# A change to a kernel

A Trainium2 kernel in raw Bass. Each change is traced through the code before it is run; then its result is given, and at the end why.

## The inputs

From the reference program:

~~~python
kernel_name = 'mk_flamingo_gated_d1_seqx_r4_5f5b74'
~~~

The reference program's inputs, by name, type and shape:

~~~text
x: float32 [4, 512, 512]
ctx_2048: float32 [4, 1024, 512]
g_xattn: float32 [1]
g_ffn: float32 [1]
L0_xattn_Wq: float32 [512, 512]
L0_xattn_bq: float32 [512]
L0_xattn_Wkv: float32 [512, 1024]
L0_xattn_bkv: float32 [1024]
L0_xattn_Wp: float32 [512, 512]
L0_xattn_bp: float32 [512]
L0_ffn_w1: float32 [2048, 512]
L0_ffn_b1: float32 [2048]
L0_ffn_ln_g: float32 [2048]
L0_ffn_ln_b: float32 [2048]
L0_ffn_w2: float32 [512, 2048]
L0_ffn_b2: float32 [512]
~~~

## The kernel

This version passes the check below. Parts that the changes do not touch are left out, as marked.

~~~python
from contextlib import ExitStack
import numpy as np
import concourse.bass as bass
from concourse import mybir
F32 = mybir.dt.float32
BF16 = mybir.dt.bfloat16
FP16 = mybir.dt.float16
ALU = mybir.AluOpType
ACT = mybir.ActivationFunctionType
AX_X = mybir.AxisListType.X
RADD = bass.bass_isa.ReduceOp.add
RMAX = bass.bass_isa.ReduceOp.max
P = 128
C = 512
CT = C // P
H = 16
D = C // H
ROWS = 4 * 512
KEYS = 4 * 1024
QT = ROWS // P
KT = KEYS // P
INNER = 2048
IT = INNER // P
EPS = 1e-5
QK_SCALE = float(np.float32(1.0) / np.float32(np.sqrt(D)))
ROUND = 1.5 * 2.0 ** 23
UP16 = 1024.0
UP16S = 1536.0
UNITS = H * QT
CHUNK = 1024
NCH = KEYS // CHUNK
STEPS = UNITS * NCH
BLK = CHUNK // P
def ds(start, size):
    return bass.ds(start, size)
def after(eng, sem, value):
    if not isinstance(value, int) or value > 0:
        eng.wait_ge(sem, value)
def pipelined(eng, total, unroll, lag, step):
    edge = -(-lag // unroll)
    for r in range(edge):
        for s in range(unroll):
            step(r * unroll + s, s)
    with eng.Fori(edge * unroll, total - unroll + 1, unroll) as g:
        for s in range(unroll):
            step(g + s, s)
    for r in range(edge):
        for s in range(unroll):
            step(total + r * unroll + s, s)
def live(g, total):
    return not isinstance(g, int) or 0 <= g < total
def unit_of(g):
    return g >> 2 if isinstance(g, int) else (g >> 2) & (UNITS - 1)
def heads(ap):
    return ap.rearrange("p (h d) -> p h d", d=D)
def per_head(ap):
    return ap.unsqueeze(2).to_broadcast([P, H, D])
class Core:
    def __init__(self, nc, stack, stage):
        self.nc, self.stack, self.stage = nc, stack, stage
    def sb(self, name, shape, dt):
        return self.stack.enter_context(self.nc.sbuf_tensor(f"{self.stage}_{name}", shape, dt))
    def ps(self, name, shape, dt):
        return self.stack.enter_context(self.nc.psum_tensor(f"{self.stage}_{name}", shape, dt))
    def sem(self, name):
        return self.stack.enter_context(self.nc.semaphore(f"{self.stage}_{name}"))
def keep_alloc(c):
    return {
        "ident32": c.sb("ident32", [P, P], F32),
        "identb": c.sb("identb", [P, P], BF16),
# ... lines 71 to 79 left out
def project_queries(nc, t, kept, next_loads):
    with ExitStack() as stack:
# ... lines 82 to 89 left out
        q_int = [c.sb(f"q_int{i}", [P, C], BF16) for i in range(2)]
        q_stage = c.sb("q_stage", [P, H // 4, ROWS], BF16)
        small = c.sb("small", [P, 3, H], F32)
        stats = c.sb("stats", [P, 6], F32)
        mv = c.sb("mv", [P, 2, 2], F32)
        sd = c.sb("sd", [P, 2], F32)
        rstd = c.sb("rstd", [P, 2], F32)
        eps = c.sb("eps", [P, 1], F32)
        w_in = [[c.sb(f"w{w}_in{i}", [P, C], F32) for i in range(2)] for w in (1, 2)]
        w_abs = [c.sb(f"w_abs{i}", [P, C], BF16) for i in range(2)]
        sums = c.sb("sums", [P, 2, QT], F32)
        total = c.sb("total", [P, 2], F32)
        total_all = c.sb("total_all", [P, 2], F32)
        ps_in = [c.ps(f"ps_in{i}", [P, CT, P], F32) for i in range(2)]
        ps_q = [c.ps(f"ps_q{i}", [P, C], F32) for i in range(2)]
        ps_t = [c.ps(f"ps_t{i}", [P, CT, P], BF16) for i in range(2)]
        q_weights_in = c.sem("q_weights_in")
        x_loaded = [c.sem(f"x_loaded{i}") for i in range(2)]
        w_loaded = [c.sem(f"w_loaded{i}") for i in range(2)]
        w_summed = c.sem("w_summed")
        q_stored = c.sem("q_stored")
        const = c.sem("const")
        ident_math = c.sem("ident_math")
        stats_ready = c.sem("stats_ready")
        rstd_ready = c.sem("rstd_ready")
        var_ready = c.sem("var_ready")
        sd_ready = c.sem("sd_ready")
        xn_ready = c.sem("xn_ready")
        x_turned = c.sem("x_turned")
        x_kept = c.sem("x_kept")
        q_ready = c.sem("q_ready")
        q_math = c.sem("q_math")
        qint_ready = c.sem("qint_ready")
        q_turned = c.sem("q_turned")
        q_kept = c.sem("q_kept")
        total_ready = c.sem("total_ready")
        total_all_ready = c.sem("total_all_ready")
        w_math = c.sem("w_math")
        x_tiles = t["x"].rearrange("b (i p) c -> p (b i) c", p=P)
        w_pieces = [t["L0_ffn_w1"].rearrange("(i p) c -> p i c", p=P),
                    t["L0_ffn_w2"].rearrange("o (j c) -> (o j) c", c=C).rearrange("(i p) c -> p i c", p=P)]
        QPER = 6
        with nc.Block() as block:
            @block.sync
            def _(sp):
                for i in range(2):
                    sp.dma_start(x_in[i][:, :], x_tiles[:, i, :]).then_inc(x_loaded[i], 16)
                sp.dma_start(wq[:, :, :], t["L0_xattn_Wq"].rearrange("(k p) n -> p k n", p=P)).then_inc(q_weights_in, 16)
                sp.dma_start(bq[:, :], t["L0_xattn_bq"].partition_broadcast(P)).then_inc(q_weights_in, 16)
                for i in range(2):
                    for w in range(2):
                        sp.dma_start(w_in[w][i][:, :], w_pieces[w][:, i, :]).then_inc(w_loaded[i], 16)
                with sp.Fori(2, QT - 1, 2) as g:
                    for s in range(2):
                        sp.wait_ge(xn_ready, g + (s - 1))
                        sp.dma_start(x_in[s][:, :], x_tiles[:, ds(g + s, 1), :]).then_inc(x_loaded[s], 16)
                        sp.wait_ge(w_summed, 2 * (g + (s - 1)))
                        for w in range(2):
                            sp.dma_start(w_in[w][s][:, :], w_pieces[w][:, ds(g + s, 1), :]).then_inc(w_loaded[s], 16)
                for buffer, source, sem in next_loads:
                    sp.dma_start(buffer, source).then_inc(sem, 16)
                sp.wait_ge(q_stored, 16 * 4 * (H // 4))
            @block.tensor
            def _(pe):
                pe.wait_ge(const, 1)
                pe.wait_ge(q_weights_in, 32)
                def step(g, s):
                    if live(g - 1, QT):
                        r = (s - 1) % 2
                        after(pe, xn_ready, g)
                        after(pe, x_kept, g - 2)
                        for k in range(CT):
                            last = pe.transpose(ps_in[r][:, k, :], norm[r][:, k * P:(k + 1) * P], kept["ident32"][:, :])
                        last.then_inc(x_turned, 1)
                    if live(g - 2, QT):
                        after(pe, x_kept, g - 1)
                        after(pe, q_math, QPER * (g - 4) + 1)
                        for k in range(CT):
                            last = pe.matmul(ps_q[s][:, :], inT[s][:, k, :], wq[:, k, :], start=(k == 0), stop=(k == CT - 1))
                        last.then_inc(q_ready, 1)
                    if live(g - 4, QT):
                        after(pe, qint_ready, g - 3)
                        after(pe, q_kept, g - 5)
                        for k in range(CT):
                            last = pe.transpose(ps_t[s][:, k, :], q_int[s][:, k * P:(k + 1) * P], kept["identb"][:, :])
                        last.then_inc(q_turned, 1)
                pipelined(pe, QT, 2, 6, step)
            @block.scalar
            def _(act):
                act.wait_ge(const, 2)
                def step(g, s):
                    if live(g, QT):
                        after(act, var_ready, g + 1)
                        after(act, xn_ready, g - 1)
                        act.activation(sd[:, s:s + 1], mv[:, s, 1:2], ACT.Sqrt, bias=eps[:, 0:1]).then_inc(sd_ready, 1)
                    if live(g, QT):
                        act.wait_ge(w_loaded[s], 16 * (g - s) + 32)
                        after(act, w_summed, 2 * g)
                    if live(g - 1, QT):
                        r = (s - 1) % 2
                        after(act, x_turned, g)
                        after(act, q_ready, g - 2)
                        act.copy(inT[r][:, :, :], ps_in[r][:, :, :]).then_inc(x_kept, 1)
                    if live(g, QT):
                        for w in range(2):
                            act.activation(w_abs[w][:, :], w_in[w][s][:, :], ACT.Abs,
                                           accum_out=sums[:, w, ds(g, 1)]).then_inc(w_summed, 1)
                    if live(g - 5, QT):
                        r = (s - 5) % 2
                        after(act, q_turned, g - 4)
                        act.copy(q_stage[:, :, ds((g - 5) * P, P)], ps_t[r][:, 0:CT, :]).then_inc(q_kept, 1)
                pipelined(act, QT, 2, 6, step)
            @block.gpsimd
            def _(pool):
                pool.memset(kept["ident32"][:, :], 0.0).then_inc(ident_math, 1)
                pool.wait_ge(ident_math, 1)
                pool.affine_select(out=kept["ident32"][:, :], in_=kept["ident32"][:, :], compare_op=ALU.not_equal,
                                   fill=1.0, base=0, pattern=[[-1, P]], channel_multiplier=1).then_inc(ident_math, 1)
                pool.wait_ge(ident_math, 2)
                pool.tensor_copy(kept["identb"][:, :], kept["ident32"][:, :])
                pool.tensor_copy(kept["ident16"][:, :], kept["ident32"][:, :]).then_inc(const, 1)
                for i in range(4):
                    pool.wait_ge(q_kept, (i + 1) * QT // 4)
                    part = slice(i * ROWS // 4, (i + 1) * ROWS // 4)
                    for g in range(H // 4):
                        pool.dma_start(t["q_ints"][4 * g:4 * g + 4, :, part].rearrange("h d r -> (h d) r"),
                                       q_stage[:, g, part]).then_inc(q_stored, 16)
                pool.wait_ge(total_ready, 1)
                pool.partition_all_reduce(total_all[:, :], total[:, :], P, RADD).then_inc(total_all_ready, 1)
            @block.vector
            def _(dve):
                dve.wait_ge(const, 1)
                dve.memset(eps[:, :], EPS).then_inc(const, 1)
                sq_tiles = kept["sq"][:, :].rearrange("p (h i) -> p h i", i=QT)
                def step(g, s):
                    if live(g, QT):
                        dve.wait_ge(x_loaded[s], 8 * (g - s) + 16)
                        after(dve, var_ready, g)
                        after(dve, xn_ready, g - 1)
                        dve.bn_stats(stats[:, :], x_in[s][:, :]).then_inc(stats_ready, 1)
                    if live(g - 1, QT):
                        after(dve, sd_ready, g)
# ... lines 232 to 234 left out
                    if live(g, QT):
                        if isinstance(g, int) and g == 0:
                            dve.wait_ge(stats_ready, 1)
                        dve.bn_aggr(mv[:, s, :], stats[:, :]).then_inc(var_ready, 1)
# ... lines 239 to 275 left out
def tiles_and_pieces(t):
    return (t["ctx_2048"].rearrange("b (i p) c -> p (b i) c", p=P),
            t["L0_ffn_w1"].rearrange("(i p) c -> p i c", p=P),
            t["L0_ffn_w2"].rearrange("(i p) (j c) -> p i j c", p=P, c=C))
def project_keys_values(nc, t, kept, wkv, bkv, weights_in, ctx_in, ctx_loaded, w_in, w_loaded):
    with ExitStack() as stack:
# ... lines 282 to 294 left out
        GRP = 8
# ... lines 296 to 326 left out
        UNROLL = 8
        NPER = 9
        with nc.Block() as block:
            @block.sync
            def _(sp):
                def step(g, s):
                    if live(g, KT) and live(g - 2, KT):
                        after(sp, ctx_turned, g - 1)
                        sp.dma_start(ctx_in[s % 2][:, :], ctx_tiles[:, ds(g, 1), :]).then_inc(ctx_loaded[s % 2], 16)
                        piece = w2_pieces[:, ds((g - s) >> 3, 1), s // 2, :] if s % 2 else w1_pieces[:, ds(g >> 1, 1), :]
                        after(sp, tern_ready, g - 1)
                        sp.dma_start(w_in[s % 2][:, :], piece).then_inc(w_loaded[s % 2], 16)
                    if s % 2 and live(g - 4, KT):
                        after(sp, parts_kept, 2 * (g - 3))
                        sp.dma_start(t["k_parts"][:, :, ds((g - 5) * P, 2 * P)].rearrange("h p r -> p h r"),
                                     k_stage[(s - 4) % 4 // 2][:, :, :]).then_inc(k_stored[(s - 4) % 4 // 2], 16)
                pipelined(sp, KT, UNROLL, 5, step)
                for i in range(KT // GRP):
                    sp.wait_ge(v_int_ready, (i + 1) * GRP)
                    sp.dma_start(t["v_ints"][:, :, i * GRP * D:(i + 1) * GRP * D].rearrange("h p k -> p h k"),
                                 v_int[i % 2][:, :, :, :].rearrange("p h k d -> p h (k d)")).then_inc(v_stored[i % 2], 16)
                for i in range(2):
                    sp.wait_ge(k_stored[i], 16 * KT // 4)
                    sp.wait_ge(v_stored[i], 16 * KT // GRP // 2)
            @block.tensor
            def _(pe):
                pe.wait_ge(weights_in, 32)
                def step(g, s):
                    if live(g, KT):
                        pe.wait_ge(ctx_loaded[s % 2], 8 * (g - s % 2) + 16)
                        after(pe, ctx_kept, g - 1)
                        for k in range(CT):
                            last = pe.transpose(ps_in[s % 2][:, k, :], ctx_in[s % 2][:, k * P:(k + 1) * P], kept["ident32"][:, :])
                        last.then_inc(ctx_turned, 1)
                    if live(g - 2, KT):
                        after(pe, tern_ready, g - 1)
                        after(pe, w_kept, g - 3)
                        for k in range(CT):
                            last = pe.transpose(ps_w[s % 2][:, k, :], tern[s % 2][:, k * P:(k + 1) * P], kept["identb"][:, :])
                        last.then_inc(w_turned, 1)
                    if live(g - 1, KT):
                        r = (s - 1) % 2
                        after(pe, ctx_kept, g)
                        after(pe, kv_math, NPER * (g - 2) + 1 if live(g - 2, KT) else 0)
                        for k in range(CT):
                            last = pe.matmul(ps_k[:, :], inT[r][:, k, :], wkv[:, k, 0:C], start=(k == 0), stop=(k == CT - 1))
                        last.then_inc(k_ready, 1)
                        after(pe, kv_math, NPER * (g - 2) + 4 if live(g - 2, KT) else 0)
                        for k in range(CT):
                            last = pe.matmul(ps_v[:, :], inT[r][:, k, :], wkv[:, k, C:2 * C], start=(k == 0), stop=(k == CT - 1))
                        last.then_inc(v_ready, 1)
                    if live(g - 3, KT):
                        r = (s - 3) % 2
                        after(pe, parts_ready, g - 2)
                        for half in range(2):
                            after(pe, parts_kept, 2 * (g - 4) + half + 1 if live(g - 4, KT) else 0)
                            for h in range(half * H // 2, (half + 1) * H // 2):
                                last = pe.transpose(ps_t[half][0:3 * D, h % (H // 2), :],
                                                    parts[r][:, h, :, :].rearrange("p a d -> p (a d)"), kept["identb"][:, :])
                            last.then_inc(parts_turned, 1)
                pipelined(pe, KT, UNROLL, 4, step)
            @block.scalar
            def _(act):
                def step(g, s):
                    if live(g, KT):
                        after(act, ctx_turned, g + 1)
                        after(act, v_ready, g - 1)
                        act.copy(inT[s % 2][:, :, :], ps_in[s % 2][:, :, :]).then_inc(ctx_kept, 1)
                    if live(g - 4, KT):
                        r = (s - 4) % 4
                        if r % 2 == 0 and live(g - 8, KT):
                            after(act, k_stored[r // 2], 4 * (g - r) - 16)
                        for half in range(2):
                            after(act, parts_turned, 2 * (g - 4) + half + 1)
                            act.copy(k_stage[r // 2][:, half * H // 2:(half + 1) * H // 2, (r % 2) * P:(r % 2 + 1) * P],
                                     ps_t[half][0:3 * D, :, :]).then_inc(parts_kept, 1)
                    if live(g - 2, KT):
                        r = (s - 2) % UNROLL
                        after(act, w_turned, g - 1)
                        if r % 2:
                            act.copy(kept["w2T"][:, r // 2 * CT:(r // 2 + 1) * CT, ds((g - 2 - r) * (P // UNROLL), P)],
                                     ps_w[s % 2][:, :, :]).then_inc(w_kept, 1)
                        else:
                            act.copy(kept["w1T"][:, :, ds((g - 2) * (P // 2), P)], ps_w[s % 2][:, :, :]).then_inc(w_kept, 1)
                    if live(g - 2, KT):
                        r = (s - 2) % 2
                        after(act, kv_math, NPER * (g - 1))
                        after(act, parts_turned, 2 * (g - 3) if live(g - 3, KT) else 0)
                        act.copy(parts[r][:, :, 0, :], heads(kq[r][:, :])).then_inc(hi_ready, 1)
                        after(act, rest_ready, g - 1)
                        act.copy(parts[r][:, :, 1, :], heads(rest[r][:, :])).then_inc(mid_ready, 1)
                pipelined(act, KT, UNROLL, 4, step)
            @block.gpsimd
            def _(pool):
                def step(g, s):
                    if live(g - 2, KT):
                        r = (s - 2) % 2
                        after(pool, hi_ready, g - 1)
                        after(pool, parts_ready, g - 3)
                        pool.tensor_tensor(heads(rest[r][:, :]), heads(kq[r][:, :]), parts[r][:, :, 0, :],
                                           ALU.subtract).then_inc(rest_ready, 1)
                        after(pool, mid_ready, g - 1)
                        pool.tensor_tensor(parts[r][:, :, 2, :], heads(rest[r][:, :]), parts[r][:, :, 1, :],
                                           ALU.subtract).then_inc(parts_ready, 1)
                pipelined(pool, KT, UNROLL, 4, step)
                pool.wait_ge(v_mag, 1)
                pool.partition_all_reduce(v_top[:, :], v_max[:, :], P, RMAX).then_inc(v_max_all, 1)
                pool.wait_ge(v_math, 3)
                for i in range(KT // GRP // 2, KT // GRP):
                    block_ = v_raw[:, i * GRP:(i + 1) * GRP, :]
                    pool.tensor_tensor(block_, block_, v_inv[:, :].unsqueeze(1).to_broadcast([P, GRP, C]), ALU.mult).then_inc(v_norm, 1)
# ... lines 438 to 498 left out
def attend(nc, t, kept, o_sum, den):
    with ExitStack() as stack:
# ... lines 501 to 534 left out
        PER_HEAD = QT * NCH
        X_LAG, T_LAG, E_LAG, V_LAG, O_LAG = 1, 7, 8, 9, 13
        UNROLL = 16
        BY_ACT = (1, 3, 5, 7, 9, 11, 14)
        def kept_inc(r):
            mine = [i for i in range(UNROLL) if (i in BY_ACT) == (r in BY_ACT)]
            return 1 if r != mine[-1] else UNROLL - len(mine) + 1
        def wait_kept(eng, g, r):
            done = sum(kept_inc(i) for i in range(r + 1) if (i in BY_ACT) == (r in BY_ACT))
            after(eng, kept_act if r in BY_ACT else kept_dve, g + (done - r))
        with nc.Block() as block:
            @block.sync
            def _(sp):
                def load(h, s):
                    after(sp, scores_ready, PER_HEAD * (h - 1) + 1 if not isinstance(h, int) or h else 0)
                    sp.dma_start(k_head[:, s * KEYS:(s + 1) * KEYS],
                                 t["k_parts"][ds(h, 1), :, :].rearrange("a p r -> p (a r)")).then_inc(head_loaded, 16)
                    for part in range(3):
                        sp.dma_start(q_head[part * D:(part + 1) * D, s * ROWS:(s + 1) * ROWS],
                                     t["q_ints"][ds(h, 1), :, :].rearrange("a p r -> p (a r)")).then_inc(head_loaded, 16)
                def load_values(h, u):
                    after(sp, pv_ready, NCH * (h * QT - 1 + u))
                    sp.dma_start(v_unit[u][:, :], t["v_ints"][ds(h, 1), :, :].rearrange("a p k -> p (a k)")).then_inc(v_loaded[u], 16)
                load(0, 0)
                load_values(0, 0)
                sp.dma_start(v_unit[1][:, :], t["v_ints"][0, :, :]).then_inc(v_loaded[1], 16)
                load(1, 1)
                with sp.Fori(1, H - 2, 2) as h:
                    for s in range(2):
                        load(h + (s + 1), s)
                        for u in range(2):
                            load_values(h + s, u)
                for u in range(2):
                    load_values(H - 1, u)
            @block.tensor
            def _(pe):
                at_unit, at_head = [0], [0]
                def step(g, s):
                    if live(g, STEPS):
                        if s == 0:
                            pe.wait_ge(head_loaded, ((g >> 6) + 1) * 64)
                            at_head[0] = pe.snap(((g >> 6) & 1) * KEYS) if not isinstance(g, int) else ((g >> 6) & 1) * KEYS
                        if s % NCH == 0:
                            at_unit[0] = pe.snap(((g >> 2) & 31) * P) if not isinstance(g, int) else ((g >> 2) & 31) * P
                        after(pe, scaled_ready, g - 1)
                        for j in range(CHUNK // 512):
                            last = pe.matmul(scores[s % 2][:, j * 512:(j + 1) * 512], q_head[:, ds(at_unit[0], P)],
                                             k_head[:, ds(at_head[0] + ((s % NCH) * CHUNK + j * 512), 512)],
                                             start=True, stop=True)
                        last.then_inc(scores_ready, 1)
                    if live(g - V_LAG, STEPS):
                        wait_kept(pe, g - V_LAG, (s - V_LAG) % UNROLL)
                    if live(g - T_LAG, STEPS):
                        r = (s - T_LAG) % 8
                        after(pe, upped_ready, g - T_LAG + 1)
                        for j in range(BLK):
                            at = (r % NCH) * CHUNK + j * P
                            last = pe.transpose(turned[r % 2][:, j, :], upped[r // NCH][:, at:at + P], kept["ident16"][:, :])
                        last.then_inc(turned_ready, 1)
                    if live(g - V_LAG, STEPS):
                        r = (s - V_LAG) % 8
                        if r % NCH == 0:
                            after(pe, o_kept, g - V_LAG - NCH)
                            pe.wait_ge(v_loaded[r // NCH], (((g - V_LAG) >> 6) + 1) * 16)
                        for j in range(BLK):
                            at = ((r % NCH) * BLK + j) * D
                            last = pe.matmul(ps_o[r // NCH][:, 0:D], probsT[r % 4][:, j, :], v_unit[r // NCH][:, at:at + D],
                                             start=(r % NCH == 0 and j == 0), stop=(r % NCH == NCH - 1 and j == BLK - 1))
                        last.then_inc(pv_ready, 1)
                pipelined(pe, STEPS, UNROLL, O_LAG, step)
            @block.vector
            def _(dve):
                dve.memset(c255[:, :], 255.0).then_inc(const, 1)
                at_unit = [0]
                def step(g, s):
                    r = (s - E_LAG) % UNROLL
                    if r not in BY_ACT and live(g - E_LAG, STEPS):
                        after(dve, turned_ready, g - E_LAG + 1)
                        dve.tensor_scalar(probsT[r % 4][:, :, :], turned[r % 2][:, :, :], -UP16, None,
                                          ALU.add).then_inc(kept_dve, kept_inc(r))
                    if s % NCH == 0 and live(g - 1, STEPS):
                        u = (s - 1) % 8 // NCH
                        after(dve, scaled_ready, g)
                        dve.tensor_reduce(bias_row[:, u:u + 1], bias[:, u * NCH:(u + 1) * NCH], AX_X,
                                          ALU.min).then_inc(row_ready, 1)
                    if live(g, STEPS):
                        if s % NCH == 0:
                            at_unit[0] = g >> 2 if isinstance(g, int) else dve.snap(unit_of(g))
                        dve.wait_ge(scores_ready, g + 1)
                        after(dve, exp_ready, g - 3)
                        dve.tensor_scalar(scaled[s % 4][:, :], scores[s % 2][:, :], kept["nsq"][:, ds(at_unit[0], 1)], None,
                                          ALU.mult, ALU.min, accum_out=bias[:, s % 8:s % 8 + 1]).then_inc(scaled_ready, 1)
                    if s % NCH == O_LAG % NCH and live(g - O_LAG, STEPS):
                        dve.wait_ge(pv_ready, g - O_LAG + NCH)
                        unit = unit_of(g - O_LAG)
                        dve.tensor_copy(o_sum[:, ds((unit & (QT - 1)) * C + (unit >> 4 & (H - 1)) * D, D)],
                                        ps_o[(s - O_LAG) % 8 // NCH][:, 0:D]).then_inc(o_kept, NCH)
                pipelined(dve, STEPS, UNROLL, O_LAG, step)
                dve.wait_ge(den_ready, UNITS)
                dve.tensor_reduce(den[:, :], den_parts[:, :].rearrange("p (u c) -> p u c", c=NCH), AX_X, ALU.add)
            @block.scalar
            def _(act):
                def step(g, s):
                    r = (s - E_LAG) % UNROLL
                    if r in BY_ACT and live(g - E_LAG, STEPS):
                        after(act, turned_ready, g - E_LAG + 1)
                        act.activation(probsT[r % 4][:, :, :], turned[r % 2][:, :, :], ACT.Copy,
                                       bias=-UP16).then_inc(kept_act, kept_inc(r))
                    if live(g - X_LAG, STEPS):
                        r = (s - X_LAG) % 8
                        u = r // NCH
                        after(act, scaled_ready, g - X_LAG + 1)
                        after(act, upped_ready, g - X_LAG - 7)
                        act.activation(expo[u][:, (r % NCH) * CHUNK:(r % NCH + 1) * CHUNK], scaled[r % 4][:, :], ACT.Exp,
                                       bias=bias[:, r:r + 1], scale=-1.0, accum_out=sums[:, r:r + 1]).then_inc(exp_ready, 1)
                        if r % NCH == NCH - 1:
                            act.wait_ge(row_ready, ((g - X_LAG) >> 2) + 1)
                            act.activation(fac[:, u * NCH:(u + 1) * NCH], bias[:, u * NCH:(u + 1) * NCH], ACT.Exp,
                                           bias=bias_row[:, u:u + 1], scale=-1.0).then_inc(fac_ready, 1)
                pipelined(act, STEPS, UNROLL, O_LAG, step)
            @block.gpsimd
            def _(pool):
                pool.wait_ge(const, 1)
                def step(unit, u):
                    if not live(unit, UNITS):
                        return
                    part = slice(u * NCH, (u + 1) * NCH)
                    pool.wait_ge(fac_ready, unit + 1)
                    after(pool, upped_ready, NCH * (unit - 1))
                    pool.tensor_tensor(fac255[:, part], fac[:, part], c255[:, :], ALU.mult).then_inc(fac255_ready, 1)
                    pool.wait_ge(fac255_ready, unit + 1)
                    after(pool, turned_ready, NCH * (unit - 1))
                    pool.tensor_tensor(den_parts[:, ds(unit * NCH, NCH)], sums[:, part], fac[:, part], ALU.mult).then_inc(den_ready, 1)
                    for j in range(NCH):
                        pool.tensor_scalar(upped[u][:, j * CHUNK:(j + 1) * CHUNK], expo[u][:, j * CHUNK:(j + 1) * CHUNK],
                                           fac255[:, u * NCH + j:u * NCH + j + 1], UP16, ALU.mult, ALU.add).then_inc(upped_ready, 1)
                pipelined(pool, UNITS, 2, 2, step)
def mix(nc, t, kept, o_sum, den, ints_T, step_1, next_loads):
    with ExitStack() as stack:
        c = Core(nc, stack, "mix")
        GRP = 4
# ... lines 676 to 723 left out
        RPER = 9
        N_LAG = GRP + 2
        x_tiles = t["x"].rearrange("b (i p) c -> p (b i) c", p=P)
        with nc.Block() as block:
            @block.sync
            def _(sp):
                sp.dma_start(wp[:, :, :], t["L0_xattn_Wp"].rearrange("(k p) n -> p k n", p=P)).then_inc(loaded, 16)
                sp.dma_start(bp[:, :], t["L0_xattn_bp"].partition_broadcast(P)).then_inc(loaded, 16)
                sp.dma_start(gate[:, :], t["g_xattn"].partition_broadcast(P)).then_inc(loaded, 16)
                for i in range(GRP):
                    sp.dma_start(x_in[i][:, :], x_tiles[:, i, :]).then_inc(x_loaded[i], 16)
                for buffer, source, sem in next_loads:
                    sp.dma_start(buffer, source).then_inc(sem, 16)
                with sp.Fori(GRP, QT - GRP + 1, GRP) as g:
                    for s in range(GRP):
                        sp.wait_ge(x_ready, g + (s - GRP + 1))
                        sp.dma_start(x_in[s][:, :], x_tiles[:, ds(g + s, 1), :]).then_inc(x_loaded[s], 16)
                for i in range(GRP):
                    sp.wait_ge(x_loaded[i], 16 * QT // GRP)
            @block.gpsimd
            def _(pool):
                pool.wait_ge(p_step_ready, 2)
                steps = p_step[:, 1, :].rearrange("p (h i) -> p h i", i=QT)
                def step(g, s):
                    if live(g, QT):
                        after(pool, out_ready, g - 1)
                        pool.tensor_tensor(heads(scaled[s % 2][:, :]), heads(o_sum[:, ds(g * C, C)]),
                                           steps[:, :, ds(g, 1)].to_broadcast([P, H, D]), ALU.mult).then_inc(scaled_ready, 1)
                        pool.wait_ge(scaled_ready, g + 1)
                        after(pool, out_turned, g - 1)
                        pool.tensor_tensor(out[s % 2][:, :], scaled[s % 2][:, :], kept["sv"][:, :], ALU.mult).then_inc(out_ready, 1)
                pipelined(pool, QT, GRP, GRP, step)
            @block.tensor
            def _(pe):
                pe.wait_ge(loaded, 48)
                def step(g, s):
                    if live(g, QT):
                        after(pe, out_kept, g - 1)
                        pe.wait_ge(out_ready, g + 1)
                        for k in range(CT):
                            last = pe.transpose(ps_in[s % 2][:, k, :], out[s % 2][:, k * P:(k + 1) * P], kept["ident32"][:, :])
                        last.then_inc(out_turned, 1)
                    if live(g - 1, QT):
                        r = (s - 1) % 2
                        after(pe, biased_ready, g - 2)
                        after(pe, out_kept, g)
                        for k in range(CT):
                            last = pe.matmul(ps_p[r][:, :], outT[r][:, k, :], wp[:, k, :], start=(k == 0), stop=(k == CT - 1))
                        last.then_inc(proj_ready, 1)
                    if live(g - N_LAG, QT):
                        after(pe, ints_kept, g - N_LAG - 1)
                        after(pe, upped_ready, g - N_LAG + 1)
                        for k in range(CT):
                            last = pe.transpose(ps_n[s % 2][:, k, :], upped[(s - N_LAG) % GRP][:, k * P:(k + 1) * P], kept["ident16"][:, :])
                        last.then_inc(ints_turned, 1)
                pipelined(pe, QT, GRP, N_LAG, step)
            @block.scalar
            def _(act):
                act.wait_ge(loaded, 48)
                act.activation(gate_tanh[:, :], gate[:, :], ACT.Tanh).then_inc(gate_ready, 1)
                act.wait_ge(const, 1)
                def step(g, s):
                    if live(g, QT):
                        after(act, proj_ready, g - 1)
                        after(act, out_turned, g + 1)
                        act.copy(outT[s % 2][:, :, :], ps_in[s % 2][:, :, :]).then_inc(out_kept, 1)
                    if live(g - N_LAG, QT):
                        after(act, ints_turned, g - N_LAG + 1)
                        act.activation(ints_T[:, :, ds((g - N_LAG) * P, P)], ps_n[s % 2][:, :, :], ACT.Copy,
                                       bias=-UP16S).then_inc(ints_kept, 1)
                    if live(g - 1, QT):
                        i = (s - 1) % GRP
                        act.wait_ge(centred_ready, g)
                        after(act, dev_ready, g - 2)
                        act.activation(squares[i % 2][:, :], centred[i][:, :], ACT.Square, accum_out=dev[:, i:i + 1]).then_inc(dev_ready, 1)
                    if s == 0 and live(g - 1, QT):
                        act.wait_ge(dev_ready, g)
                        act.activation(sd[:, 0, :], dev[:, :], ACT.Sqrt, bias=eps[:, 0:1], scale=1.0 / C).then_inc(sd_ready, 1)
                        act.wait_ge(ms_ready, g >> 2)
                        act.activation(sd[:, 1, :], rms_in[:, :], ACT.Sqrt, bias=eps[:, 0:1]).then_inc(rms_ready, 1)
                pipelined(act, QT, GRP, N_LAG, step)
            @block.vector
            def _(dve):
# ... lines 807 to 811 left out
                def step(g, s):
                    if live(g, QT):
# ... lines 814 to 828 left out
                        dve.tensor_reduce(row[:, 0, s:s + 1], centred[s][:, :], AX_X, ALU.max,
                                          apply_absolute_value=True).then_inc(max_ready, 1)
                    if s == GRP - 1 and live(g, QT):
                        group = g >> 2
                        done = group * RPER
# ... lines 834 to 861 left out
def feed_forward(nc, t, kept, x1, ints_T, step_1, rows, loaded):
    with ExitStack() as stack:
        c = Core(nc, stack, "ffn")
        GRP = 4
        NG = QT // GRP
        NB = INNER // C
        b1, ln_g, ln_b, b2, gate = rows
        gate_tanh = c.sb("gate_tanh", [P, 1], F32)
        eps = c.sb("eps", [P, 1], F32)
        pre = [c.sb(f"pre{i}", [P, INNER], F32) for i in range(GRP)]
        act_out = [c.sb(f"act_out{i}", [P, INNER], F32) for i in range(GRP)]
        squares = c.sb("squares", [P, INNER], BF16)
        upped = [c.sb(f"upped{i}", [P, INNER], FP16) for i in range(2)]
# ... lines 875 to 889 left out
        ps_t = [c.ps(f"ps_t{i}", [P, IT // 2, P], FP16) for i in range(2)]
        ps_o = [c.ps(f"ps_o{i}", [P, C], F32) for i in range(2)]
        const = c.sem("const")
        gate_ready = c.sem("gate_ready")
        h_ready = c.sem("h_ready")
        pre_ready = c.sem("pre_ready")
        silu_ready = c.sem("silu_ready")
        gelu_ready = c.sem("gelu_ready")
        mean_ready = c.sem("mean_ready")
        dev_ready = c.sem("dev_ready")
        sd_ready = c.sem("sd_ready")
        rstd_ready = c.sem("rstd_ready")
        shift_ready = c.sem("shift_ready")
        norm_ready = c.sem("norm_ready")
        gain_ready = c.sem("gain_ready")
        y_ready = c.sem("y_ready")
        y_sq_ready = c.sem("y_sq_ready")
        y_max_ready = c.sem("y_max_ready")
        rms_ready = c.sem("rms_ready")
        row_math = c.sem("row_math")
        upped_ready = c.sem("upped_ready")
        ints_turned = c.sem("ints_turned")
        ints_kept = c.sem("ints_kept")
        out_ready = c.sem("out_ready")
        biased_ready = c.sem("biased_ready")
        result_ready = c.sem("result_ready")
        stored = [c.sem(f"stored{i}") for i in range(2)]
        RPER = 7
        out_tiles = t["out"].rearrange("b (i p) c -> p (b i) c", p=P)
        with nc.Block() as block:
            @block.sync
            def _(sp):
                with sp.Fori(0, QT - 1, 2) as g:
                    for s in range(2):
                        sp.wait_ge(result_ready, g + (s + 1))
                        sp.dma_start(out_tiles[:, ds(g + s, 1), :], x1[:, ds((g + s) * C, C)]).then_inc(stored[s], 16)
                for s in range(2):
                    sp.wait_ge(stored[s], 16 * QT // 2)
            @block.tensor
            def _(pe):
                def round_(G, _):
                    def first_product(i):
                        if live(G, NG):
                            tile = G * GRP + i
                            ints = pe.snap(tile * P) if not isinstance(tile, int) else tile * P
                            for j in range(NB):
                                after(pe, pre_ready, (tile - 1) * NB + (j + 1))
                                for k in range(CT):
                                    last = pe.matmul(ps_h[j][:, :], ints_T[:, k, ds(ints, P)], kept["w1T"][:, k, j * C:(j + 1) * C],
                                                     start=(k == 0), stop=(k == CT - 1))
                                last.then_inc(h_ready, 1)
                    def turn(i):
                        if live(G - 2, NG):
                            tile = (G - 2) * GRP + i
                            pe.wait_ge(upped_ready, tile + 1)
                            for half in range(2):
                                after(pe, ints_kept, 2 * tile - 1 + half)
                                for k in range(IT // 2):
                                    at = (half * (IT // 2) + k) * P
                                    last = pe.transpose(ps_t[half][:, k, :], upped[i % 2][:, at:at + P], kept["ident16"][:, :])
                                last.then_inc(ints_turned, 1)
                    def second_product(i):
                        if live(G - 2, NG):
                            tile = (G - 2) * GRP + i
                            pe.wait_ge(ints_kept, 2 * (tile + 1))
                            after(pe, biased_ready, tile - 1)
                            for k in range(IT):
                                last = pe.matmul(ps_o[i % 2][:, :], intsT2[i][:, k, :], kept["w2T"][:, k, :],
                                                 start=(k == 0), stop=(k == IT - 1))
                            last.then_inc(out_ready, 1)
                    first_product(0)
                    turn(0)
                    turn(1)
                    first_product(1)
                    turn(2)
                    turn(3)
                    first_product(2)
                    first_product(3)
                    for i in range(GRP):
                        second_product(i)
                pipelined(pe, NG, 1, 3, round_)
            @block.scalar
            def _(act):
                act.wait_ge(loaded, 80)
                act.activation(gate_tanh[:, :], gate[:, :], ACT.Tanh).then_inc(gate_ready, 1)
                act.wait_ge(const, 2)
                def round_(G, _):
                    if live(G - 1, NG):
                        act.wait_ge(dev_ready, G * GRP)
                        act.activation(sd[:, :], dev[:, :], ACT.Sqrt, bias=eps[:, 0:1], scale=1.0 / INNER).then_inc(sd_ready, 1)
                    if live(G - 2, NG):
                        act.wait_ge(y_sq_ready, (G - 1) * GRP)
                        act.activation(rms[:, :], y_sq[:, :], ACT.Sqrt, bias=eps[:, 0:1], scale=1.0 / INNER).then_inc(rms_ready, 1)
                    if live(G - 1, NG):
                        for i in range(GRP):
                            act.wait_ge(shift_ready, G)
                            after(act, upped_ready, (G - 2) * GRP + (i + 1))
                            act.activation(act_out[i][:, :], pre[i][:, :], ACT.Identity, bias=shift[:, i:i + 1],
                                           scale=rstd[:, i:i + 1]).then_inc(norm_ready, 1)
                    if live(G, NG):
                        first = G * GRP
                        for i in range(GRP):
                            act.wait_ge(pre_ready, (first + i + 1) * NB)
                            act.activation(pre[i][:, :], pre[i][:, :], ACT.Silu).then_inc(silu_ready, 1)
                        for i in range(GRP):
                            act.wait_ge(silu_ready, first + i + 1)
                            act.activation(pre[i][:, :], pre[i][:, :], ACT.Gelu, accum_out=h_sum[:, i:i + 1]).then_inc(gelu_ready, 1)
                        for i in range(GRP):
                            after(act, dev_ready, first + i)
                            act.wait_ge(mean_ready, first + i + 1)
                            act.activation(squares[:, :], pre[i][:, :], ACT.Square, bias=mean_neg[:, i:i + 1],
                                           accum_out=dev[:, i:i + 1]).then_inc(dev_ready, 1)
                        act.wait_ge(dev_ready, first + GRP)
                    if live(G - 1, NG):
                        first = (G - 1) * GRP
                        for i in range(GRP):
                            after(act, y_sq_ready, first + i)
                            act.wait_ge(y_ready, first + i + 1)
                            act.activation(squares[:, :], act_out[i][:, :], ACT.Square, accum_out=y_sq[:, i:i + 1]).then_inc(y_sq_ready, 1)
                pipelined(act, NG, 1, 3, round_)
            @block.gpsimd
            def _(pool):
                pool.memset(inv_n[:, :], -1.0 / INNER).then_inc(const, 1)
                pool.wait_ge(const, 2)
                pool.wait_ge(loaded, 80)
                def round_(G, _):
                    if live(G - 1, NG):
                        pool.wait_ge(mean_ready, G * GRP)
                        pool.wait_ge(rstd_ready, G)
                        pool.tensor_tensor(shift[:, :], mean_neg[:, :], rstd[:, :], ALU.mult).then_inc(shift_ready, 1)
                        for i in range(GRP):
                            pool.wait_ge(norm_ready, (G - 1) * GRP + (i + 1))
                            pool.tensor_tensor(act_out[i][:, :], act_out[i][:, :], ln_g[:, :], ALU.mult).then_inc(gain_ready, 1)
                    if live(G, NG):
                        for i in range(GRP):
                            pool.wait_ge(gelu_ready, G * GRP + (i + 1))
                            pool.tensor_tensor(mean_neg[:, i:i + 1], h_sum[:, i:i + 1], inv_n[:, i:i + 1], ALU.mult).then_inc(mean_ready, 1)
                pipelined(pool, NG, 1, 3, round_)
            @block.vector
            def _(dve):
                dve.memset(eps[:, :], EPS).then_inc(const, 1)
                dve.wait_ge(loaded, 80)
                dve.wait_ge(gate_ready, 1)
                def round_(G, _):
                    if live(G - 1, NG):
                        dve.wait_ge(sd_ready, G)
                        dve.reciprocal(rstd[:, :], sd[:, :]).then_inc(rstd_ready, 1)
                    if live(G - 2, NG):
                        first = (G - 2) * GRP
                        done = (G - 2) * RPER
# ... lines 1040 to 1052 left out
                    def quantise(i):
                        if live(G - 2, NG):
                            tile = (G - 2) * GRP + i
                            after(dve, ints_turned, 2 * (tile - 1))
                            dve.tensor_scalar(upped[i % 2][:, :], act_out[i][:, :], row[:, 4, i:i + 1], UP16S,
                                              ALU.mult, ALU.add).then_inc(upped_ready, 1)
                    def keep(i):
                        if live(G - 2, NG):
                            tile = (G - 2) * GRP + i
                            after(dve, out_ready, tile - GRP + 1)
                            for half in range(2):
                                dve.wait_ge(ints_turned, 2 * tile + 1 + half)
                                dve.tensor_scalar(intsT2[i][:, half * (IT // 2):(half + 1) * (IT // 2), :], ps_t[half][:, :, :],
                                                  -UP16S, None, ALU.add).then_inc(ints_kept, 1)
                    def first_product(i):
                        if live(G, NG):
                            tile = G * GRP + i
                            at = dve.snap(tile) if not isinstance(tile, int) else tile
                            after(dve, norm_ready, tile - GRP + 1)
                            for j in range(NB):
                                dve.wait_ge(h_ready, tile * NB + (j + 1))
                                dve.scalar_tensor_tensor(pre[i][:, j * C:(j + 1) * C], ps_h[j][:, :], step_1[:, ds(at, 1)],
                                                         b1[:, j * C:(j + 1) * C], ALU.mult, ALU.add).then_inc(pre_ready, 1)
                    def offset(i):
                        if live(G - 1, NG):
                            tile = (G - 1) * GRP + i
                            dve.wait_ge(gain_ready, tile + 1)
                            dve.tensor_tensor(act_out[i][:, :], act_out[i][:, :], ln_b[:, :], ALU.add).then_inc(y_ready, 1)
                            dve.wait_ge(y_ready, tile + 1)
                            dve.tensor_reduce(y_max[:, i:i + 1], act_out[i][:, :], AX_X, ALU.max,
                                              apply_absolute_value=True).then_inc(y_max_ready, 1)
                    def second_product(i):
                        if live(G - 2, NG):
                            tile = (G - 2) * GRP + i
                            after(dve, result_ready, tile)
                            dve.wait_ge(out_ready, tile + 1)
                            dve.scalar_tensor_tensor(biased[:, :], ps_o[i % 2][:, :], step_2[:, i:i + 1], b2[:, :],
                                                     ALU.mult, ALU.add).then_inc(biased_ready, 1)
                            dve.wait_ge(biased_ready, tile + 1)
                            dve.scalar_tensor_tensor(x1[:, ds(tile * C, C)], biased[:, :], gate_tanh[:, 0:1], x1[:, ds(tile * C, C)],
                                                     ALU.mult, ALU.add).then_inc(result_ready, 1)
                    quantise(0)
# ... lines 1095 to 1105 left out
                    for i in range(GRP):
                        offset(i)
                        second_product(i)
                pipelined(dve, NG, 1, 3, round_)
def gated_layer(nc, x, ctx_2048, g_xattn, g_ffn, L0_xattn_Wq, L0_xattn_bq, L0_xattn_Wkv, L0_xattn_bkv, L0_xattn_Wp, L0_xattn_bp,
                L0_ffn_w1, L0_ffn_b1, L0_ffn_ln_g, L0_ffn_ln_b, L0_ffn_w2, L0_ffn_b2, out):
    t = {
# ... lines 1113 to 1117 left out
        "k_parts": nc.dram_tensor("k_parts", (H, 3 * D, KEYS), BF16, kind="Internal").ap(),
        "q_ints": nc.dram_tensor("q_ints", (H, D, ROWS), BF16, kind="Internal").ap(),
        "v_ints": nc.dram_tensor("v_ints", (H, P, KT * D), BF16, kind="Internal").ap(),
    }
    with ExitStack() as stack:
        c = Core(nc, stack, "layer")
        kept = keep_alloc(c)
        with ExitStack() as kv_stack:
# ... lines 1126 to 1139 left out
            project_keys_values(nc, t, kept, wkv, bkv, kv_loaded, ctx_in, ctx_loaded, w_in, w_loaded)
        o_sum = c.sb("o_sum", [P, ROWS // P * C], F32)
        den = c.sb("den", [P, UNITS], F32)
        attend(nc, t, kept, o_sum, den)
        ints_T = c.sb("ints_T", [P, CT, ROWS], BF16)
        step_1 = c.sb("step_1", [P, QT], F32)
        sources = (L0_ffn_b1, L0_ffn_ln_g, L0_ffn_ln_b, L0_ffn_b2, g_ffn)
        rows = [c.sb(name, [P, source.shape[0]], F32) for name, source in zip(("b1", "ln_g", "ln_b", "b2", "gate"), sources)]
        rows_loaded = c.sem("rows_loaded")
        mix(nc, t, kept, o_sum, den, ints_T, step_1,
            [(row[:, :], source.partition_broadcast(P), rows_loaded) for row, source in zip(rows, sources)])
        feed_forward(nc, t, kept, o_sum, ints_T, step_1, rows, rows_loaded)
_INS = ["x", "ctx_2048", "g_xattn", "g_ffn", "L0_xattn_Wq", "L0_xattn_bq", "L0_xattn_Wkv", "L0_xattn_bkv", "L0_xattn_Wp", "L0_xattn_bp",
        "L0_ffn_w1", "L0_ffn_b1", "L0_ffn_ln_g", "L0_ffn_ln_b", "L0_ffn_w2", "L0_ffn_b2"]
_OUTS = [((4, 512, C), "float32")]
def kernel(**inputs):
# ... lines 1156 to 1161 left out
    for name in _INS:
        a = _np.ascontiguousarray(inputs[name])
        arrays[f"in_{name}_dram"] = a
        args.append(nc.dram_tensor(f"in_{name}_dram", a.shape, _mybir.dt.from_np(a.dtype), kind="ExternalInput").ap())
    for i, (shape, dtype) in enumerate(_OUTS):
        dt = _mybir.dt.from_np(_np.dtype(dtype))
        args.append(nc.dram_tensor(f"out_{i}_dram", shape, dt, kind="ExternalOutput").ap())
    gated_layer(nc, *args)
    r = _run(nc, [arrays], core_ids=[0])
    return r.results[0]["out_0_dram"]
~~~

## The check

Each version is built for the chip and then run in the instruction-level simulator with its race detector on. The run must end, and the outputs must be finite and agree with the reference within bounds. A version can fail by a data race, a semaphore race, a deadlock, NaN or inf, wrong values, a read of memory that it has not written, or a refusal by the build. The simulator fills memory that was never written with NaN and refuses most reads of bytes that still belong to an earlier tile.

## Change 1, to the kernel above

~~~diff
--- before.py
+++ after.py
@@ -108,6 +108,7 @@
         w_loaded = [c.sem(f"w_loaded{i}") for i in range(2)]
         w_summed = c.sem("w_summed")
         q_stored = c.sem("q_stored")
+        last_q_stored = c.sem("last_q_stored")
         const = c.sem("const")
         ident_math = c.sem("ident_math")
         stats_ready = c.sem("stats_ready")
@@ -129,6 +130,12 @@
         w_pieces = [t["L0_ffn_w1"].rearrange("(i p) c -> p i c", p=P),
                     t["L0_ffn_w2"].rearrange("o (j c) -> (o j) c", c=C).rearrange("(i p) c -> p i c", p=P)]
         QPER = 6
+        def store_queries(eng, i, stored):
+            eng.wait_ge(q_kept, (i + 1) * QT // 4)
+            part = slice(i * ROWS // 4, (i + 1) * ROWS // 4)
+            for g in range(H // 4):
+                eng.dma_start(t["q_ints"][4 * g:4 * g + 4, :, part].rearrange("h d r -> (h d) r"),
+                              q_stage[:, g, part]).then_inc(stored, 16)
         with nc.Block() as block:
             @block.sync
             def _(sp):
@@ -148,7 +155,9 @@
                             sp.dma_start(w_in[w][s][:, :], w_pieces[w][:, ds(g + s, 1), :]).then_inc(w_loaded[s], 16)
                 for buffer, source, sem in next_loads:
                     sp.dma_start(buffer, source).then_inc(sem, 16)
-                sp.wait_ge(q_stored, 16 * 4 * (H // 4))
+                store_queries(sp, 3, last_q_stored)
+                sp.wait_ge(q_stored, 16 * 3 * (H // 4))
+                sp.wait_ge(last_q_stored, 16 * (H // 4))
             @block.tensor
             def _(pe):
                 pe.wait_ge(const, 1)
@@ -208,12 +217,8 @@
                 pool.wait_ge(ident_math, 2)
                 pool.tensor_copy(kept["identb"][:, :], kept["ident32"][:, :])
                 pool.tensor_copy(kept["ident16"][:, :], kept["ident32"][:, :]).then_inc(const, 1)
-                for i in range(4):
-                    pool.wait_ge(q_kept, (i + 1) * QT // 4)
-                    part = slice(i * ROWS // 4, (i + 1) * ROWS // 4)
-                    for g in range(H // 4):
-                        pool.dma_start(t["q_ints"][4 * g:4 * g + 4, :, part].rearrange("h d r -> (h d) r"),
-                                       q_stage[:, g, part]).then_inc(q_stored, 16)
+                for i in range(3):
+                    store_queries(pool, i, q_stored)
                 pool.wait_ge(total_ready, 1)
                 pool.partition_all_reduce(total_all[:, :], total[:, :], P, RADD).then_inc(total_all_ready, 1)
             @block.vector
@@ -902,6 +907,7 @@
         shift_ready = c.sem("shift_ready")
         norm_ready = c.sem("norm_ready")
         gain_ready = c.sem("gain_ready")
+        gain_last = c.sem("gain_last")
         y_ready = c.sem("y_ready")
         y_sq_ready = c.sem("y_sq_ready")
         y_max_ready = c.sem("y_max_ready")
@@ -916,6 +922,8 @@
         stored = [c.sem(f"stored{i}") for i in range(2)]
         RPER = 7
         out_tiles = t["out"].rearrange("b (i p) c -> p (b i) c", p=P)
+        def by_vector(G, i):
+            return isinstance(G, int) and G == NG and i % 2 == 1
         with nc.Block() as block:
             @block.sync
             def _(sp):
@@ -1018,6 +1026,8 @@
                         pool.wait_ge(rstd_ready, G)
                         pool.tensor_tensor(shift[:, :], mean_neg[:, :], rstd[:, :], ALU.mult).then_inc(shift_ready, 1)
                         for i in range(GRP):
+                            if by_vector(G, i):
+                                continue
                             pool.wait_ge(norm_ready, (G - 1) * GRP + (i + 1))
                             pool.tensor_tensor(act_out[i][:, :], act_out[i][:, :], ln_g[:, :], ALU.mult).then_inc(gain_ready, 1)
                     if live(G, NG):
@@ -1076,7 +1086,12 @@
                     def offset(i):
                         if live(G - 1, NG):
                             tile = (G - 1) * GRP + i
-                            dve.wait_ge(gain_ready, tile + 1)
+                            if by_vector(G, i):
+                                dve.wait_ge(norm_ready, tile + 1)
+                                dve.tensor_tensor(act_out[i][:, :], act_out[i][:, :], ln_g[:, :], ALU.mult).then_inc(gain_last, 1)
+                                dve.wait_ge(gain_last, (i + 1) // 2)
+                            else:
+                                dve.wait_ge(gain_ready, tile + 1 - sum(by_vector(G, j) for j in range(i)))
                             dve.tensor_tensor(act_out[i][:, :], act_out[i][:, :], ln_b[:, :], ALU.add).then_inc(y_ready, 1)
                             dve.wait_ge(y_ready, tile + 1)
                             dve.tensor_reduce(y_max[:, i:i + 1], act_out[i][:, :], AX_X, ALU.max,
~~~

### Trace

**Step 1. The diff in order.**
- Hunk 1 adds semaphore `last_q_stored` to the query stage.
- Hunk 2 adds the helper `store_queries(eng, i, stored)`, which waits on `q_kept` and issues four DMAs from `q_stage` to `q_ints`.
- Hunk 3: sync issues part 3 on `last_q_stored`, then waits `q_stored` to 192 and `last_q_stored` to 64, replacing one wait to 256.
- Hunk 4: gpsimd issues parts 0 to 2 only, on `q_stored`.
- Hunk 5 adds semaphore `gain_last` to the feed-forward stage.
- Hunk 6 adds `by_vector(G, i)`, true for an integer G equal to NG and odd i.
- Hunk 7: gpsimd skips the `ln_g` multiply where `by_vector` holds.
- Hunk 8: vector does that multiply in `offset`, counts it on `gain_last`, and otherwise waits on `gain_ready` at a lowered value.

**Step 2. Names and scope.** `store_queries` uses `q_kept`, `t` and `q_stage`, all bound before the helper is called; its parameter `stored` is a query-stage semaphore. `by_vector` uses `NG = QT // GRP` = 4, bound at the top of `feed_forward`. Two semaphores are added in different stages, each stage printing some thirty or fewer of its own against 256 on the core. No SBUF or PSUM is added.

**Step 3. Do the query stores cover the same bytes?** Part i is columns `i * 512` to `(i + 1) * 512`; each of four g moves `q_stage[:, g, part]`, 128 partitions by 512 BF16, to four heads by 32 rows of `q_ints`. Gpsimd does i = 0, 1, 2 and sync does i = 3, so columns 0 to 2047 are each written once. Merging `h d` is uniform: h steps D rows and d one row. Source and destination are both BF16, so no cast is asked of the sync queue; the Trainium skill's DMA page ties casts and accumulation to gpsimd and lets plain copies go from sync. Coverage is intact.

**Step 4. Is the part 3 read ordered after its writer?** Scalar writes `q_stage[:, :, ds((g - 5) * P, P)]` with `.then_inc(q_kept, 1)`, one per tile, 16 in all. Sync waits `(3 + 1) * 16 // 4` = 16, so the copies of tiles 12 to 15 have finished, since only that one engine counts `q_kept` and it is a strict FIFO. Gpsimd's waits are 4, 8 and 12. Each reader waits for its own columns.

**Step 5. Do the counts of completions hold?** The Trainium skill's DMA page warns that DMAs sharing one semaphore may be told apart only by the full sum. Gpsimd posts 3 × 4 × 16 = 192 on `q_stored`, and sync waits for exactly 192. Sync posts 4 × 16 = 64 on `last_q_stored` and waits 64. Both waits ask for every increment there is, and the two issuing queues no longer share a count. `q_stage` therefore cannot be released under a DMA in flight, nor `q_ints` read early by `attend`.

**Step 6. Can sync block someone by waiting on `q_kept` 16?** At that point its x loads, weight loads and `next_loads` are already issued. Scalar's copies and the waits ahead of them need, among others, `q_turned`, `x_turned`, `q_ready`, `w_loaded` and `w_summed`, all fed in the end by loads sync has issued before. Nothing after sync's wait feeds the pipeline inside this block. No cycle arises.

**Step 7. What did the removed gpsimd wait also order?** Gpsimd formerly met `q_kept` 16 before `pool.wait_ge(total_ready, 1)` and `partition_all_reduce`. The reduction reads `total` and writes `total_all`, with `total_ready` as its own wait. Neither buffer is touched by the q copies. The vector tail behind `total_all_ready` is left out, so whether it touches anything scalar still uses cannot be read; no printed line leans on the lost order.

**Step 8. When is `by_vector` true?** `pipelined(…, NG, 1, 3, round_)` has edge 3: G = 0, 1, 2 as integers, then `Fori(3, 4, 1)` gives one trip with a register G = 3, then integers 4, 5, 6. The multiply is live for `live(G - 1, NG)`, so G = 1 to 4. In the `Fori` trip `by_vector` returns False, since G = 3 is not NG = 4, and the sum is 0; the wait is `tile + 1 - 0`. Only G = 4, i = 1 and 3 (tiles 13 and 15) move.

**Step 9. `gain_ready` by hand.** First trip, G = 1: gpsimd counts 1 to 4, vector waits 1 to 4. Trip G = 3: counts 9 to 12, waits 9 to 12. At G = 4 gpsimd does i = 0, giving 13, and i = 2, giving 14. Vector at i = 0 waits 12 + 1 − 0 = 13. At i = 2 it waits 14 + 1 − 1 = 14. The values match; at i = 2 the 14th increment can only be tile 14's. No other printed line waits on `gain_ready`; the vector lines left out cannot be checked for one.

**Step 10. `gain_last` by hand.** At i = 1 the multiply makes it 1 and the wait is `(1 + 1) // 2` = 1. At i = 3 it makes 2 and the wait is 2. Those are the sole increments. The add thus starts after the product has landed, which the Trainium skill's vector page requires, as its DRAIN does not protect a same-engine read after write.

**Step 11. Are the operands of the moved multiply ready?** Vector waits `norm_ready` at 14 and 16. Scalar's Identity activation increments it once per tile in order, so tiles 13 and 15 are written. `ln_g` comes by DMA; vector begins with `dve.wait_ge(loaded, 80)`, five loads of 16. Both inputs are FP32 SBUF starting at partition 0, so the different-quadrant hang does not apply. Does gpsimd still touch `act_out[1]` or `[3]`? `continue` skips both its wait and its write. Scalar's Square waits `y_ready` as before, and that follows the add.

**Step 12. New waiting in vector's order.** At G = 4, `norm_ready` 14 needs `shift_ready` 4 and `upped_ready` 2 × 4 + 2 = 10, and 16 needs `upped_ready` 12. The old `gain_ready` waits 14 and 16 could only be met after those same norms, so vector waits on nothing further upstream than before. Gpsimd's i = 2 waits `norm_ready` 15, independent of vector's i = 1. Scalar issues all four norms before its Square waits, so no circle closes. Dropped gpsimd waits protected only the dropped writes: `shift` is not rewritten, since at G = 5 the branch is dead.

**Step 13. Weighing.** The numerical result is unchanged in form: FP32 multiply, then FP32 add. The riskiest new access is vector's in-place multiply of `act_out[i]` right after scalar's write, closed by `dve.wait_ge(norm_ready, tile + 1)` before it and `dve.wait_ge(gain_last, (i + 1) // 2)` after it. The remaining doubt lies in left-out vector lines. The forecast is a pass.

Verdict before the run: it passes the check (chance of passing: 93 in 100).

### Result

The version passed the check.

## Why change 1 passed

A near version failed with a semaphore race:

~~~text
SemaphoreRace: SP (I-100) increments semaphore 111:q_q_stored from 192 to 208 and is not ordered after Pool (I-756)'s wait for it >= 192, which can be met by Pool (I-440) (incremented it to 16), Pool (I-441) (incremented it to 32), Pool (I-442) (incremented it to 48), Pool (I-443) (incremented it to 64), Pool (I-445) (incremented it to 80), Pool (I-446) (incremented it to 96), Pool (I-447) (incremented it to 112), Pool (I-448) (incremented it to 128), Pool (I-450) (incremented it to 144), Pool (I-451) (incremented it to 160), Pool (I-452) (incremented it to 176), Pool (I-453) (incremented it to 192) and also by Pool (I-441) (incremented it to 32), Pool (I-442) (incremented it to 48), Pool (I [cut]
~~~

From that version to this one:

~~~diff
--- before.py
+++ after.py
@@ -109,4 +109,5 @@
         w_summed = c.sem("w_summed")
         q_stored = c.sem("q_stored")
+        last_q_stored = c.sem("last_q_stored")
         const = c.sem("const")
         ident_math = c.sem("ident_math")
@@ -130,10 +131,10 @@
                     t["L0_ffn_w2"].rearrange("o (j c) -> (o j) c", c=C).rearrange("(i p) c -> p i c", p=P)]
         QPER = 6
-        def store_queries(eng, i):
+        def store_queries(eng, i, stored):
             eng.wait_ge(q_kept, (i + 1) * QT // 4)
             part = slice(i * ROWS // 4, (i + 1) * ROWS // 4)
             for g in range(H // 4):
                 eng.dma_start(t["q_ints"][4 * g:4 * g + 4, :, part].rearrange("h d r -> (h d) r"),
-                              q_stage[:, g, part]).then_inc(q_stored, 16)
+                              q_stage[:, g, part]).then_inc(stored, 16)
         with nc.Block() as block:
             @block.sync
@@ -155,6 +156,7 @@
                 for buffer, source, sem in next_loads:
                     sp.dma_start(buffer, source).then_inc(sem, 16)
-                store_queries(sp, 3)
-                sp.wait_ge(q_stored, 16 * 4 * (H // 4))
+                store_queries(sp, 3, last_q_stored)
+                sp.wait_ge(q_stored, 16 * 3 * (H // 4))
+                sp.wait_ge(last_q_stored, 16 * (H // 4))
             @block.tensor
             def _(pe):
@@ -217,5 +219,5 @@
                 pool.tensor_copy(kept["ident16"][:, :], kept["ident32"][:, :]).then_inc(const, 1)
                 for i in range(3):
-                    store_queries(pool, i)
+                    store_queries(pool, i, q_stored)
                 pool.wait_ge(total_ready, 1)
                 pool.partition_all_reduce(total_all[:, :], total[:, :], P, RADD).then_inc(total_all_ready, 1)
~~~

The place most easily broken is the split of the query stores over two issuing engines. Gpsimd now counts 3 × 4 × 16 = 192 on `q_stored` and sync counts 4 × 16 = 64 on `last_q_stored`. Each wait, `sp.wait_ge(q_stored, 16 * 3 * (H // 4))` and `sp.wait_ge(last_q_stored, 16 * (H // 4))`, asks for all that one issuer adds, so only one set of increments can meet it.

In the near version `store_queries(sp, 3)` also counted on `q_stored`. The message names SP raising that semaphore from 192 to 208 without being ordered after a Pool wait for at least 192, a value that Pool's own twelve stores reach. No printed gpsimd line waits on `q_stored`, so where that Pool wait comes from is not shown. The rule behind the message, for DMA increments such as these: one that a wait does not count must be ordered after that wait or after the increments that the wait counts. The DMA page supports it with its advice against sharing one semaphore between DMAs in flight. In the kernel before the change, gpsimd was the only issuer on `q_stored`.

In the feed-forward stage, `dve.wait_ge(norm_ready, tile + 1)` orders vector's in-place multiply after scalar's write, and the separate `gain_last` leaves `gain_ready` to gpsimd alone.

The trace in hindsight. The forecast was right. Step 5 decided it: 192 and 64 are full totals on two semaphores, and it says that the two issuing queues no longer share a count, which is what the near version lacked. Steps 9 and 10 recount correctly: `gain_ready` ends at 14 with waits 13 and 14, and `gain_last` reaches 1 and 2. Step 12's 10 and 12 for `upped_ready` follow from `(G - 2) * GRP + (i + 1)` at G = 4.

The words "no longer" in step 5 are wrong against the kernel before the change, where gpsimd alone counted on `q_stored`. Steps 7 and 9 left open the vector lines not printed, for `total_all_ready` and for another wait on `gain_ready`; the pass settles both under the simulator, and no chip run is shown.

To carry over. When part of a series of DMA stores moves from gpsimd to another issuing engine, check that each issuer counts on its own semaphore and that every increment a wait does not count is ordered after that wait or after the increments that the wait counts.
